# A change to a kernel

A Trainium2 kernel in raw Bass. Each change is traced through the code before it is run; then its result is given, and at the end why.

## The inputs

The reference program's inputs, by name, type and shape:

~~~text
L0_attn_x: float32 [4, 1024, 256]
L0_attn_in_proj_w: float32 [2176, 256]
L0_attn_conv_w: float32 [1024, 1, 4]
L0_attn_conv_b: float32 [1024]
L0_attn_A_param: float32 [16, 64, 64]
L0_attn_ln_w: float32 [1024]
L0_attn_ln_b: float32 [1024]
L0_attn_out_proj_w: float32 [256, 1024]
L0_ffn_router_weight: float32 [16, 256]
L0_ffn_e_bias: float32 [16]
L0_ffn_gate_w: float32 [16, 128, 256]
L0_ffn_up_w: float32 [16, 128, 256]
L0_ffn_down_w: float32 [16, 256, 128]
L0_ffn_sh_gate_w: float32 [256, 256]
L0_ffn_sh_up_w: float32 [256, 256]
L0_ffn_sh_down_w: float32 [256, 256]
~~~

## The kernel

This version passes the check below. Parts that the changes do not touch are left out, as marked.

~~~python
from contextlib import ExitStack
import concourse.bass as bass
from concourse import mybir
P = 128
D = 256
KT = D // P
TOK = 4096
TILE = 512
SUB = TILE // P
NT = TOK // TILE
E = 16
SH = 2
# ... lines 13 to 27 left out
GBUF = 4
# ... lines 29 to 36 left out
TAKEN = -2.0e38
LN_EPS = 1e-5
DI = 1024
CT = DI // P
NST = 64
HALF = P // 2
TAPS = 4
# ... lines 44 to 56 left out
    for par in range(2):
        body(par, par)
    with eng.Fori(1, NT // 2 - 1) as i:
        for par in range(2):
            body(i * 2 + par, par)
    for par in range(2):
        body(NT - 2 + par, par)
def more(t, ahead):
    return not isinstance(t, int) or t + ahead < NT
# ... lines 66 to 88 left out
def ffn_block(nc, ctx, whole, consts, label, src, dst, scratch, w, shared_sems, nth):
    ident, upper, ones_m = consts["ident"], consts["upper"], consts["ones"]
    def sb(name, shape, dt=F32):
        return ctx.enter_context(nc.sbuf_tensor(f"{label}_{name}", shape, dt))
# ... lines 93 to 117 left out
    bias = sb("bias", [P, E])
    later = sb("later", [P, GROUPS])
    half_neg = sb("half_neg", [P, SUB])
# ... lines 121 to 181 left out
    y_in_psum = sem("y_in_psum")
# ... lines 183 to 228 left out
    def _(sp):
# ... lines 230 to 256 left out
        sp.dma_start(bias[:], w["e_bias"].partition_broadcast(P)).then_inc(small_in, 16)
# ... lines 258 to 293 left out
    def _(pool):
        G = nc.gpsimd
        pool.wait_ge(consts["ready"], consts["count"])
        G.memset(half_neg[:], -0.5).then_inc(init_done, 1)
        for g in range(NG):
            G.memset(seg[g][:], 1.0).then_inc(init_done, 1)
        pool.wait_ge(init_done, 1 + NG)
        if fresh:
            G.memset(blank, 0.0).then_inc(init_done, 1)
        for g in range(NG):
            G.memset(seg[g][:, :, 0:1], 0.0).then_inc(init_done, 1)
        pool.wait_ge(init_done, 1 + 2 * NG + fresh)
        def rstd_of(t):
            pool.wait_ge(var_ready, t + 1)
            G.tensor_tensor(rstd[:, t], var[:, t], half_neg[:], ALU.pow).then_inc(rstd_ready, 1)
# ... lines 309 to 345 left out
    def _(act):
        A = nc.scalar
        def normalize(t):
            act.wait_ge(x_in[t], 16)
            act.wait_ge(nbias_ready, t + 1)
            for s in range(SUB):
                A.activation(xn[:, t * SUB + s, :], xin[:, t, s, :], ACT.Identity, bias=nbias[:, t, s:s + 1],
                             scale=rstd[:, t, s:s + 1]).then_inc(xn_ready, 1)
        def take_xT(k):
            act.wait_ge(xT_in_psum, k + 1)
            A.copy(xT[:, k % 2], xT_ps[:, k % 2]).then_inc(xT_ready, 1)
# ... lines 357 to 363 left out
        def silu(j):
# ... lines 365 to 368 left out
            else:
                A.activation(sg[:, j % 2, :], gu_ps[:, j % 2, 0:2 * P], ACT.Silu).then_inc(silu_done, 1)
        def take_y(g, i, yy):
            n = routed_before(g) + i
            act.wait_ge(y_in_psum, yy + 1)
            if n >= YO:
                act.wait_ge(yo_stored[n % YO], 16 * (n // YO))
            A.copy(yo[:, n % YO, :], y_ps[:, yy % 2]).then_inc(y_out, 1)
# ... lines 377 to 397 left out
    def _(dve):
        V = nc.vector
        links = [0]
        def link(ins):
            links[0] += 1
            ins.then_inc(chain, 1)
            dve.wait_ge(chain, links[0])
        def new_chain():
            dve.sem_clear(chain)
            links[0] = 0
        def statistics(t):
            new_chain()
            dve.wait_ge(x_in[t], 16)
            for s in range(SUB):
                link(V.bn_stats(bn[:, s, :], xin[:, t, s, :]))
            for s in range(SUB):
                link(V.bn_aggr(mv[:, t, s, :], bn[:, s, :]))
            V.tensor_scalar(var[:, t], mv[:, t, :, 1], LN_EPS, None, ALU.add).then_inc(var_ready, 1)
        def shift_of(t):
            dve.wait_ge(rstd_ready, t + 1)
            V.scalar_tensor_tensor(out=nbias[:, t], in0=mv[:, t, :, 0], scalar=-1.0, in1=rstd[:, t],
                                   op0=ALU.mult, op1=ALU.mult).then_inc(nbias_ready, 1)
# ... lines 420 to 453 left out
        def route_top_experts(g):
            new_chain()
            seek, found, top8 = by_block(seek_of, g, E + 4), by_block(found_of, g, E + 4), by_block(top8_of, g, 8)
            for s in range(GB[g]):
                ins = V.max(top8[:, s, :], seek[:, s, :])
            link(ins)
            link(V.memset(top8[:, :, 4:8], SENTINEL))
            for s in range(GB[g]):
                ins = V.match_replace(found[:, s, :], top8[:, s, :], seek[:, s, :], TAKEN)
# ... lines 463 to 485 left out
        def place_rows(g):
# ... lines 487 to 492 left out
            for s in range(GB[g]):
                ins = V.max(s8[:, s, :], slot[:, s, :])
# ... lines 495 to 512 left out
        def route_weights(g):
# ... lines 514 to 520 left out
            V.tensor_tensor(wt, wt, tsum.unsqueeze(2).broadcast_to([P, GB[g], E]), ALU.mult).then_inc(weights_ready, 1)
# ... lines 522 to 529 left out
        def gate(j):
            dve.wait_ge(silu_done, j + 1)
            if UNITS[j][0] == "routed":
                V.tensor_tensor(h[:, j % 2, :].rearrange("p (s i) -> p s i", s=2),
                                gu_ps[:, j % 2].rearrange("p (s c) -> p s c", s=2)[:, :, P:2 * P],
                                sg[:, j % 2, :].rearrange("p (s i) -> p s i", s=2), ALU.mult).then_inc(h_ready, 1)
            else:
                V.tensor_tensor(hT[:, j % 4], gu_ps[:, j % 2, 2 * P:4 * P], sg[:, j % 2, :], ALU.mult).then_inc(hT_done[j % 2], 1)
# ... lines 538 to 540 left out
        def take_part(r, yy):
            dve.wait_ge(y_in_psum, yy + 1)
# ... lines 543 to 545 left out
            V.scalar_tensor_tensor(out=part, in0=y_ps[:, yy % 2], scalar=0.5, in1=part,
                                   op0=ALU.mult, op1=ALU.add).then_inc(part_out, 1)
        def combine(g, b):
# ... lines 549 to 554 left out
            for k in range(4):
                ins = V.scalar_tensor_tensor(out=xin[:, n // SUB, n % SUB, :], in0=gbuf[:, n % GBUF, k, :],
# ... lines 557 to 560 left out
            ins.then_inc(combined, 1)
# ... lines 562 to 654 left out
    def _(pe):
# ... lines 656 to 717 left out
        def down(j, yy, experts):
# ... lines 719 to 732 left out
            last.then_inc(y_in_psum, 1)
# ... lines 734 to 785 left out
def attn_block(nc, ctx, whole, consts, label, src, dst, scratch, w, used):
    ident = consts["ident"]
    def sb(name, shape, dt=F32):
        return ctx.enter_context(nc.sbuf_tensor(f"{label}_{name}", shape, dt))
# ... lines 790 to 793 left out
    mm_ps = psum("mm_ps", [P, 2, TILE])
    xu_ps = psum("xu_ps", [P, 2, TILE])
    zy_ps = psum("zy_ps", [P, 2, TILE])
    y_ps = psum("y_ps", [P, 2, TILE])
    xs = sb("xs", [P, 2, CT, TILE])
    win_hi = sb("win_hi", [P, KT, NCOL], F32R)
    win_lo = sb("win_lo", [P, KT, NCOL], F32R)
    wout = sb("wout", [P, CT, 2, D], F32R)
    taps = sb("taps", [P, CT, TAPS])
    vecs = sb("vecs", [P, 3, CT])
    bias_out = sb("bias_out", [P, D])
# ... lines 805 to 810 left out
    half_neg = sb("half_neg", [P, SUB])
    x_ln = sb("x_ln", [P, SUB, D])
    xn = sb("xn", [P, SUB, D])
# ... lines 814 to 817 left out
    xT_hi = sb("xT_hi", [P, 2, KT, TILE], F32R)
    xT_lo = sb("xT_lo", [P, 2, KT, TILE], F32R)
    bc = sb("bc", [P, 2, TILE])
    g = sb("g", [P, 3, TILE])
    g1_hi = sb("g1_hi", [P, 2, TILE], F32R)
    g1_lo = sb("g1_lo", [P, 2, TILE], F32R)
    g23_hi = sb("g23_hi", [P, 2, TILE], F32R)
    g23_lo = sb("g23_lo", [P, 2, TILE], F32R)
# ... lines 826 to 830 left out
    raw = sb("raw", [P, 2, TAPS - 1 + TILE])
    zeros = sb("zeros", [P, TAPS - 1])
    expo = raw[:].rearrange("p a t -> p (a t)")[:, 0:3 * P].rearrange("p (i t) -> p i t", i=3)
    ones = raw[:].rearrange("p a t -> p (a t)")[:, 3 * P:4 * P]
    tap0 = sb("tap0", [P, TILE])
    carry = sb("carry", [P, CT, TAPS - 1])
    X_hi = sb("X_hi", [P, DI], F32R)
    X_lo = sb("X_lo", [P, DI], F32R)
    S = sb("S", [P, DI])
    S_hi = sb("S_hi", [P, DI], F32R)
    S_lo = sb("S_lo", [P, DI], F32R)
    sz = sb("sz", [P, DI])
    yn = sb("yn", [P, DI])
    ybn = sb("ybn", [P, 2, 6])
# ... lines 845 to 850 stand in the diff
    ga = sb("ga", [P, PAIRS])
    gs = sb("gs", [P, PAIRS])
    gx, gb, gc, gh = (S[:, i * P:(i + 1) * P] for i in range(4))
    gbc = S[:, 4 * P:6 * P].rearrange("p (k t) -> p k t", k=2)
    pick = sb("pick", [P, 2])
# ... lines 856 to 863 stand in the diff
    def after(eng, name, count):
        if not isinstance(count, int) or count > 0:
            eng.wait_ge(s[name], count)
    def settle(eng):
        eng.wait_ge(s["init_p"], INIT_P)
# ... lines 869 to 875 left out
    wout_raw = stage[:, KT * NCOL:KT * NCOL + CT * D].rearrange("p (c d) -> p c d", c=CT)
# ... lines 877 to 881 left out
    def _(sp):
        def load_x(t):
            if isinstance(t, int):
# ... lines 885 to 893 left out
        sp.dma_start(rate[0:HALF, :], w["A"][0, :].rearrange("(n o) -> n o", o=1)).then_inc(s["rate_in"], 16)
        sp.dma_start(rate[HALF:P, :], w["A"][0, :].rearrange("(n o) -> n o", o=1)).then_inc(s["rate_in"], 16)
# ... lines 896 to 900 left out
        sp.dma_start(S[:, 0:CT * NST].rearrange("p (j n) -> p j n", n=NST),
                     w["A"].rearrange("(j p) n -> p j n", p=P)).then_inc(s["a_in"], 16)
        sp.dma_start(sz[:, 0:NST], w["A"][0, :].partition_broadcast(P)).then_inc(s["a_in"], 16)
# ... lines 904 to 909 left out
        def tile_of(v, t):
            if isinstance(t, int):
# ... lines 912 to 919 left out
        def store(t):
            settle(sp)
            to = tile_of(dst_v, t)
            sp.wait_ge(s["out_added"], SUB * (t + 1))
            sp.dma_start(to, x_res[:]).then_inc(s["stored"], 16)
        def load_res(t):
# ... lines 926 to 928 left out
            sp.dma_start(x_res[:], of).then_inc(s["res_in"], 16)
        def tile(t, par):
            if more(t, 2):
                load_x(t + 2)
            for q in range(SUB):
# ... lines 934 to 939 left out
                with sp.If(general == 1):
                    settle(sp)
                    sp.wait_ge(s["z_ready"], chunks)
# ... lines 943 to 965 left out
    def _(pool):
        links = [0]
        def link(ins):
            links[0] += 1
            ins.then_inc(s["pchain"], 1)
            pool.wait_ge(s["pchain"], links[0])
        def new_chain():
            pool.sem_clear(s["pchain"])
            links[0] = 0
        G = nc.gpsimd
        made = [0]
        def make(ins):
            made[0] += 1
            ins.then_inc(s["init_p"], 1)
# ... lines 980 to 995 left out
        make(G.affine_select(out=causal[:], in_=causal[:], compare_op=ALU.is_ge, fill=0, base=0, pattern=[[1, P]],
                             channel_multiplier=-1))
        make(G.affine_select(out=pick[:, 0:1], in_=ones[:, 0:1], compare_op=ALU.is_ge, fill=0.0, base=HALF - 1,
                             pattern=[[0, 1]], channel_multiplier=-1))
        make(G.affine_select(out=pick[:, 1:2], in_=ones[:, 0:1], compare_op=ALU.is_ge, fill=0.0, base=-HALF,
                             pattern=[[0, 1]], channel_multiplier=1))
        def rstd_of(t):
            pool.wait_ge(s["var_ready"], t + 1)
            G.tensor_tensor(rstd[:], var[:], half_neg[:], ALU.pow).then_inc(s["rstd_ready"], 1)
        def scale_bc(t, par, parts=range(3)):
            pool.wait_ge(s["bc_copied"], 2 * (t + 1))
            for i in parts:
                k, n = ((0, P), (1, P), (0, HALF))[i]
                G.tensor_tensor(g[0:n, i, :].rearrange("p (q t) -> p q t", q=SUB),
                                bc[0:n, k, :].rearrange("p (q t) -> p q t", q=SUB),
                                tab[0:n, i, :].unsqueeze(1).broadcast_to([n, SUB, P]), ALU.mult).then_inc(s["g_ready"], 1)
        def rest_of_m(t, par):
            pool.wait_ge(s["m_hi_ready"], t + 1)
            G.tensor_tensor(m_lo[:, par], m_full[:], m_hi[:, par].bitcast(F32), ALU.subtract).then_inc(s["m_lo_ready"], 1)
        def first_tap(t, par, j):
            new_chain()
            settle(pool)
            pool.wait_ge(s["raw_ready"], CT * t + j + 1)
            after(pool, "tap0_ready", CT * t + j)
            before = raw[:, j % 2, 0:TAPS - 1]
            end = raw[:, j % 2, TILE:TILE + TAPS - 1]
            if par == 0:
                link(G.tensor_tensor(carry[:, j, :], end, zeros[:], ALU.add))
                link(G.memset(before, 0.0))
            else:
                link(G.tensor_tensor(before, carry[:, j, :], zeros[:], ALU.add))
                link(G.tensor_copy(carry[:, j, :], end))
            if isinstance(t, int) and t == 0 and j % 2:
                pool.sem_inc(s["tap0_ready"], 1)
                return
            link(G.tensor_scalar(tap0[:], raw[:, j % 2, 0:TILE], taps[:, j, 0:1], None, ALU.mult))
            G.tensor_tensor(xs[:, par, j, :], xs[:, par, j, :], tap0[:], ALU.add).then_inc(s["tap0_ready"], 1)
        pool.wait_ge(s["init_a"], 1)
        G.tensor_scalar(rate[:], rate[:], -1.0, -MAX_RATE, ALU.mult, ALU.max).then_inc(s["rate_ready"], 1)
# ... lines 1035 to 1037 left out
        G.tensor_tensor(win_lo[:, :, a:b], win_raw[1][:, :, 0:b - a], win_hi[:, :, a:b].bitcast(F32), ALU.subtract).then_inc(s["w_lo"], 1)
# ... lines 1039 to 1042 left out
        for j in range(CT):
            first_tap(0, 0, j)
# ... lines 1045 to 1047 left out
        pool.wait_ge(s["w_lo_v"], 3)
        pool.wait_ge(s["init_a"], 8)
        first_tap(1, 1, 0)
        pool.wait_ge(s["flag_ready"], 1)
        general = pool.value_load(flag[0:1, 0:1], min_val=0, max_val=1)
        def tile(t, par):
# ... lines 1054 to 1074 stand in the diff
                    first_tap(t + 2, par, 0)
                if q == 1 and more(t, 2):
                    rstd_of(t + 2)
        pairs_of_tiles(pool, tile)
    @block.scalar
    def _(act):
        A = nc.scalar
        act.wait_ge(s["rate_in"], 32)
        A.activation(rate[:], rate[:], ACT.Exp).then_inc(s["init_a"], 1)
        act.wait_ge(s["rate_ready"], 1)
        act.wait_ge(s["init_p"], INIT_P)
        A.activation(tab[:], expo, ACT.Exp, scale=rate[:, 0:1]).then_inc(s["init_a"], 1)
        act.wait_ge(s["init_a"], 2)
        A.mul(tab[0:HALF, 0, HALF:P], ones[0:HALF, 0:HALF], 0.0).then_inc(s["init_a"], 1)
        A.activation(chunk_decay[:], rate[:], ACT.Exp, scale=float(P)).then_inc(s["init_a"], 1)
        for n, (a, b) in enumerate(PIECES):
            act.wait_ge(s[f"w_in{n}"], 16)
            A.copy(win_hi[:, :, a:b], win_raw[n]).then_inc(s["w_hi"], 1)
        def round_xT(t, par):
            act.wait_ge(s["xT_in_psum"], t + 1)
            A.copy(xT_hi[:, par], mm_ps[:]).then_inc(s["xT_hi_ready"], 1)
        def copy_bc(t, par, i):
            act.wait_ge(s["bc_in_psum"], 2 * t + i + 1)
            after(act, "g_ready", 3 * t)
            A.copy(bc[:, i, :], mm_ps[:, i, :]).then_inc(s["bc_copied"], 1)
        def round_g(t, par):
            act.wait_ge(s["g_ready"], 3 * (t + 1))
            A.copy(g1_hi[:, par, :], g[:, 0, :]).then_inc(s["g_hi_ready"], 1)
            A.copy(g23_hi[:, 0, :], g[:, 1, :]).then_inc(s["g_hi_ready"], 1)
            A.copy(g23_hi[0:HALF, 1, :], g[0:HALF, 2, :]).then_inc(s["g_hi_ready"], 1)
        def round_bo(t, par):
            act.wait_ge(s["bo_in_psum"], t + 1)
            A.copy(bo_hi[:, par].rearrange("p q t -> p (q t)"), mm_ps[:, 0, :]).then_inc(s["bo_hi_ready"], 1)
        def round_m(t, par):
            act.wait_ge(s["m_masked"], t + 1)
            A.copy(m_hi[:, par], m_full[:]).then_inc(s["m_hi_ready"], 1)
        def copy_xp(t, par, j):
            act.wait_ge(s["xp_in_psum"], CT * t + j + 1)
            after(act, "conv_done", CT * t + j - 1)
            A.copy(raw[:, j % 2, TAPS - 1:], mm_ps[:, j % 2, :])
            A.activation(xs[:, par, j, :], mm_ps[:, j % 2, :], ACT.Identity, bias=vecs[:, 0, j:j + 1],
                         scale=taps[:, j, TAPS - 1:TAPS]).then_inc(s["raw_ready"], 1)
        def silu_x(t, par, j):
            act.wait_ge(s["conv_done"], CT * t + j + 1)
            A.activation(xs[:, par, j, :], xs[:, par, j, :], ACT.Silu).then_inc(s["xs_ready"], 1)
        def round_ynT(c):
            act.wait_ge(s["yn_in_psum"], c + 1)
            after(act, "out_in_psum", c)
            A.copy(ynT_hi[:].rearrange("p c t -> p (c t)"), zy_ps[:].rearrange("p b t -> p (b t)")).then_inc(s["ynT_hi_ready"], 1)
        def round_X(c):
# ... lines 1125 to 1130 stand in the diff
            A.activation(sz[:], zy_ps[:].rearrange("p b t -> p (b t)"), ACT.Silu).then_inc(s["z_ready"], 1)
        round_xT(0, 0)
        act.wait_ge(s["ga_in"], 16)
        A.activation(ga[:], ga[:], ACT.Exp).then_inc(s["init_a"], 1)
        act.wait_ge(s["init_a"], 5)
        A.activation(ga[:], ga[:], ACT.Exp, scale=-1.0).then_inc(s["init_a"], 1)
        act.wait_ge(s["a_in"], 32)
        A.activation(sz[:, NST:2 * NST], sz[:, 0:NST], ACT.Exp).then_inc(s["init_a"], 1)
# ... lines 1139 to 1143 left out
        copy_xp(0, 0, 0)
        copy_xp(0, 0, 1)
        for j in range(2, CT):
            if j == 2:
                act.wait_ge(s["bias_in_psum"], 1)
                A.copy(bias_out[:], y_ps[:, 0, 0:D]).then_inc(s["init_a"], 1)
            silu_x(0, 0, j - 2)
            copy_xp(0, 0, j)
            if j == 3:
                act.wait_ge(s["init_v"], 2)
                A.copy(wout[:, :, 0, :], wout_raw).then_inc(s["w_hi"], 1)
            if j == 4:
                round_g(0, 0)
        round_bo(0, 0)
        silu_x(0, 0, CT - 2)
        silu_x(0, 0, CT - 1)
        round_m(0, 0)
        round_xT(1, 1)
        round_X(0)
# ... lines 1163 to 1169 stand in the diff
            nx = 1 - par
            for q in range(SUB):
# ... lines 1172 to 1186 stand in the diff
                            settle(act)
                            act.wait_ge(s["gbc_out"], 16 * (t + 1))
                            copy_bc(t + 1, nx, 0)
                        with act.Else():
# ... lines 1191 to 1213 stand in the diff
    def _(dve):
        V = nc.vector
        links = [0]
        def link(ins):
            links[0] += 1
            ins.then_inc(s["chain"], 1)
            dve.wait_ge(s["chain"], links[0])
        def new_chain():
            dve.sem_clear(s["chain"])
            links[0] = 0
        def statistics(t):
            new_chain()
            dve.wait_ge(s["x_in"], 16 * (t + 1))
            for i in range(SUB):
                link(V.bn_stats(bn[:, i, :], x_ln[:, i, :]))
            for i in range(SUB):
                link(V.bn_aggr(mv[:, i, :], bn[:, i, :]))
            V.tensor_scalar(var[:], mv[:, :, 1], LN_EPS, None, ALU.add).then_inc(s["var_ready"], 1)
        def normalize(t):
            dve.wait_ge(s["rstd_ready"], t + 1)
            after(dve, "xT_in_psum", t)
            for i in range(SUB):
                V.tensor_scalar(xn[:, i, :], x_ln[:, i, :], mv[:, i, 0:1], rstd[:, i:i + 1],
                                ALU.subtract, ALU.mult).then_inc(s["xn_ready"], 1)
            dve.wait_ge(s["xn_ready"], SUB * (t + 1))
            V.memset(bn[:, 0, 0:1], 0.0).then_inc(s["ln_read"], 1)
        def rest_of_xT(t, par):
            dve.wait_ge(s["xT_hi_ready"], t + 1)
            V.tensor_tensor(xT_lo[:, par], mm_ps[:], xT_hi[:, par].bitcast(F32), ALU.subtract).then_inc(s["xT_lo_ready"], 1)
        def rest_of_g(t, par):
            dve.wait_ge(s["g_hi_ready"], 3 * (t + 1))
            for i in range(3):
                gh_, gl_, n = ((g1_hi[:, par, :], g1_lo[:, par, :], P), (g23_hi[:, 0, :], g23_lo[:, 0, :], P),
                               (g23_hi[:, 1, :], g23_lo[:, 1, :], HALF))[i]
                V.tensor_tensor(gl_[0:n], g[0:n, i, :], gh_[0:n].bitcast(F32), ALU.subtract).then_inc(s["g_lo_ready"], 1)
        def rest_of_bo(t, par):
            dve.wait_ge(s["bo_hi_ready"], t + 1)
            V.tensor_tensor(bo_lo[:, par].rearrange("p q t -> p (q t)"), mm_ps[:, 0, :],
                            bo_hi[:, par].rearrange("p q t -> p (q t)").bitcast(F32), ALU.subtract).then_inc(s["bo_lo_ready"], 1)
        def mask_m(t, par):
            settle(dve)
            dve.wait_ge(s["m_in_psum"], t + 1)
# ... lines 1256 to 1271 stand in the diff
                            ynT_hi[:].rearrange("p c t -> p (c t)").bitcast(F32), ALU.subtract).then_inc(s["ynT_lo_ready"], 1)
# ... lines 1273 to 1280 stand in the diff
        a, b = PIECES[0]
        dve.wait_ge(s["w_hi"], 1)
        V.tensor_tensor(win_lo[:, :, a:b], win_raw[0], win_hi[:, :, a:b].bitcast(F32), ALU.subtract).then_inc(s["w_lo_v"], 1)
        rest_of_xT(0, 0)
        a, b = SPLIT[1]
        dve.wait_ge(s["w_hi"], 2)
        V.tensor_tensor(win_lo[:, :, a:b], win_raw[1][:, :, a:b], win_hi[:, :, a:b].bitcast(F32), ALU.subtract).then_inc(s["w_lo_v"], 1)
        new_chain()
# ... lines 1289 to 1296 left out
        V.tensor_tensor(flag_f[:, 0:1], flag_f[:, 0:1], flag_f[:, 1:2], ALU.add).then_inc(s["init_v"], 1)
        dve.wait_ge(s["flag_sum"], 1)
        V.tensor_scalar(flag[:], zy_ps[:, 0, 0:1], 0.5, None, ALU.is_gt).then_inc(s["flag_ready"], 1)
        statistics(1)
        normalize(1)
        for j in range(CT):
            if j == 2:
                dve.wait_ge(s["bias_in_psum"], 1)
                V.tensor_tensor(wout_raw, wout_raw, vecs[:, 1, :].unsqueeze(2).broadcast_to([P, CT, D]),
                                ALU.mult).then_inc(s["init_v"], 1)
            if j == 5:
                dve.wait_ge(s["w_hi"], 3)
                V.tensor_tensor(wout[:, :, 1, :], wout_raw, wout[:, :, 0, :].bitcast(F32), ALU.subtract).then_inc(s["w_lo_v"], 1)
            convolve(0, 0, j)
            if j == 5:
                rest_of_g(0, 0)
        rest_of_bo(0, 0)
        mask_m(0, 0)
        rest_of_xT(1, 1)
        dve.wait_ge(s["flag_ready"], 1)
        general = dve.value_load(flag[0:1, 0:1], min_val=0, max_val=1)
        def rest_of_X(c):
            dve.wait_ge(s["X_hi_ready"], c + 1)
# ... lines 1320 to 1325 stand in the diff
                c = SUB * t + q
                start = isinstance(c, int) and c == 0
                first = par == 0 and q == 0
                if not start:
                    rest_of_ynT(c - 1)
                with dve.If(general == 1):
                    new_chain()
# ... lines 1333 to 1339 left out
                    with dve.Fori(0, PAIRS) as pair:
# ... lines 1341 to 1343 left out
                        V.tensor_tensor(gx, gx, gb, ALU.mult).then_inc(s["gchain"], 1)
                        dve.wait_ge(s["gchain"], 1)
                        V.tensor_tensor_scan(gh, ga[:, bass.ds(pair, 1)].broadcast_to([P, P]), gx,
                                             gs[:, bass.ds(pair, 1)], ALU.mult, ALU.add).then_inc(s["gchain"], 1)
# ... lines 1348 to 1350 left out
                        V.tensor_tensor(gh, gh, gc, ALU.mult).then_inc(s["gh_ready"], 1)
                    V.memset(flag_f[:, 1:2], 0.0).then_inc(s["S_ready"], 1)
                    settle(dve)
                    dve.wait_ge(s["S_ready"], c + 1)
                with dve.Else():
                    dve.wait_ge(s["u_in_psum"], c + 1)
                    after(dve, "S_lo_ready", c)
                    u = xu_ps[:].rearrange("p b t -> p (b t)")
                    if first:
                        V.tensor_copy(S[:], u).then_inc(s["S_ready"], 1)
# ... lines 1361 to 1401 stand in the diff
    @block.tensor
    def _(pe):
        def product(out, w_hi, w_lo, x_hi, x_lo, start, stop):
            nc.tensor.matmul(out, w_hi, x_hi, start=start, stop=False)
            nc.tensor.matmul(out, w_hi, x_lo, start=False, stop=False)
            return nc.tensor.matmul(out, w_lo, x_hi, start=False, stop=stop)
        def transpose_xn(t):
            pe.wait_ge(s["xn_ready"], SUB * (t + 1))
            after(pe, "raw_ready", CT * t)
            for k in range(KT):
                for i in range(SUB):
                    last = nc.tensor.transpose(mm_ps[:, k, i * P:(i + 1) * P], xn[:, i, k * P:(k + 1) * P], ident[:])
            last.then_inc(s["xT_in_psum"], 1)
# ... lines 1415 to 1419 left out
        def project_bc(t, par):
            for i, col in enumerate((COL_BC, COL_CB)):
                if isinstance(t, int) and t == 0:
                    pe.wait_ge(s["xT_lo_ready"], 1)
                else:
                    pe.wait_ge(s["raw_ready"], CT * t + i + 1)
                project(mm_ps[:, i, :], col, par).then_inc(s["bc_in_psum"], 1)
# ... lines 1427 to 1429 left out
        def decays(t, par):
            pe.wait_ge(s["raw_ready"], CT * t + (CT if isinstance(t, int) and t == 0 else 6))
            pe.wait_ge(s["g_lo_ready"], 3 * (t + 1))
            for q in range(SUB):
                last = nc.tensor.transpose(mm_ps[:, 0, q * P:(q + 1) * P], g[:, 1, q * P:(q + 1) * P], ident[:])
            last.then_inc(s["bo_in_psum"], 1)
            for q in range(SUB):
                a = q * P
                for blk in range(2):
                    b_hi = g1_hi[0:HALF, par, a:a + P] if blk == 0 else g23_hi[0:HALF, 1, a:a + P]
                    b_lo = g1_lo[0:HALF, par, a:a + P] if blk == 0 else g23_lo[0:HALF, 1, a:a + P]
                    t0 = a + blk * HALF
                    last = product(mm_ps[:, 1, t0:t0 + HALF], b_hi, b_lo, g23_hi[0:HALF, 0, t0:t0 + HALF],
                                   g23_lo[0:HALF, 0, t0:t0 + HALF], True, True)
            last.then_inc(s["m_in_psum"], 1)
        def transpose_yn(c):
            pe.wait_ge(s["z_ready"], min(c + 2, SUB * NT) if isinstance(c, int) else c + 2)
            pe.wait_ge(s["yn_ready"], c + 1)
            for j in range(CT):
                last = nc.tensor.transpose(zy_ps[:, j // SUB, (j % SUB) * P:(j % SUB + 1) * P], yn[:, j * P:(j + 1) * P], ident[:])
            last.then_inc(s["yn_in_psum"], 1)
        def project_out(c):
# ... lines 1452 to 1459 stand in the diff
        def project_z(c, par, q, n):
            if n == 0:
                after(pe, "ynT_lo_ready", c - 1)
            col = COL_Z + n * TILE
            for k in range(KT):
                xh, xl = xT_hi[:, par, k, q * P:(q + 1) * P], xT_lo[:, par, k, q * P:(q + 1) * P]
                last = product(zy_ps[:, n, :], xh, xl, win_hi[:, k, col:col + TILE], win_lo[:, k, col:col + TILE],
                               k == 0, k == KT - 1)
            if n == 1:
                last.then_inc(s["z_in_psum"], 1)
        def transpose_x(t, c, par, q):
            if q == 0:
# ... lines 1472 to 1480 stand in the diff
        pe.wait_ge(consts["ident_ready"], consts["ident_count"])
        transpose_xn(0)
        pe.wait_ge(s["w_lo_v"], 1)
        project_bc(0, 0)
        pe.wait_ge(s["w_lo_v"], 2)
# ... lines 1486 to 1493 left out
        for j in range(CT):
            last = nc.tensor.matmul(y_ps[:, 0, 0:D], vecs[:, 2, j:j + 1].broadcast_to([P, P]), wout_raw[:, j, :],
# ... lines 1496 to 1499 left out
        decays(0, 0)
# ... lines 1501 to 1504 left out
        project_z(0, 0, 0, 0)
        transpose_x(0, 0, 0, 0)
        project_z(0, 0, 0, 1)
# ... lines 1508 to 1512 left out
        def tile(t, par):
            nx = 1 - par
            for q in range(SUB):
                c = SUB * t + q
                start = isinstance(c, int) and c == 0
# ... lines 1518 to 1520 left out
                pe.wait_ge(s["X_lo_ready"], c + 1)
                with pe.If(general == 1):
                    nc.tensor.matmul(xu_ps[:, 0, 0:2], ident[:], pick[:], start=True, stop=True).then_inc(s["u_in_psum"], 1)
                with pe.Else():
                    if q == 0:
                        pe.wait_ge(s["bo_lo_ready"], t + 1)
                    for n in range(2):
                        cols = slice(n * TILE, (n + 1) * TILE)
# ... lines 1529 to 1536 stand in the diff
                        pe.wait_ge(s["gh_ready"], 1)
                        pe.sem_clear(s["gh_ready"])
                        nc.tensor.matmul(y_ps[:].rearrange("p b t -> p (b t)")[:, bass.ds(pair * 2, 2)], gh, pick[:],
                                         start=True, stop=True).then_inc(s["pair_done"], 1)
                    nc.tensor.matmul(y_ps[:, 1, TILE - 2:TILE], gh, pick[:], start=True, stop=True).then_inc(s["y_in_psum"], 1)
                with pe.Else():
                    if q == 0:
                        pe.wait_ge(s["m_lo_ready"], t + 1)
                    if not first:
                        pe.wait_ge(s["S_lo_ready"], c)
                    for n in range(2):
                        cols = slice(n * TILE, (n + 1) * TILE)
                        last = product(y_ps[:, n, :], m_hi[:, par, q, :], m_lo[:, par, q, :], X_hi[:, cols], X_lo[:, cols],
                                       True, first)
                        if not first:
                            ca = slice(q * P, (q + 1) * P)
# ... lines 1553 to 1576 stand in the diff
                    if q == 1:
                        project_x(t + 1, nx, 5, "raw_ready", CT * (t + 1) + 4)
                    if q == 2:
                        project_x(t + 1, nx, 7, "m_masked", t + 2)
                if q == 3 and more(t, 2):
                    project_x(t + 2, par, 1, "xT_lo_ready", t + 3)
        pairs_of_tiles(pe, tile)
        transpose_yn(SUB * NT - 1)
        project_out(SUB * NT - 1)
def program(nc, x, in_proj, out_proj, conv_w, conv_b, ln_w, ln_b, A, A_pairs, gate_up, down, router, e_bias, out):
    def scratch(name, shape):
        return nc.dram_tensor(name, shape, F32, kind="Internal").ap()
    x1, x2 = scratch("x1", [TOK, D]), scratch("x2", [TOK, D])
    ffn_w = dict(gate_up=gate_up, down=down, router=router, e_bias=e_bias)
    attn_w = dict(in_proj=in_proj, out_proj=out_proj, conv_w=conv_w, conv_b=conv_b, ln_w=ln_w, ln_b=ln_b, A=A,
                  A_pairs=A_pairs)
    with ExitStack() as whole:
# ... lines 1594 to 1599 left out
        def step(ins):
            steps[0] += 1
            ins.then_inc(ready, 1)
# ... lines 1603 to 1616 left out
        rows = dict(xg=[scratch(f"xg{g}", [2 * RP[g] * P, D]) for g in range(2)],
                    yg=[scratch(f"yg{g}", [2 * RP[g] * P, D]) for g in range(NG)])
# ... lines 1619 to 1621 left out
        with ExitStack() as ctx:
            attn_block(nc, ctx, whole, consts, "at", x1, x2,
                       dict(x_rows=scratch("x_rows", [DI, P]), bc_rows=scratch("bc_rows", [2, P, 2, TILE])), attn_w,
# ... lines 1625 to 1627 left out
def kernel(**inputs):
# ... lines 1629 to 1642 left out
    arrays = dict(
# ... lines 1644 to 1650 left out
        A=i[attn + "A_param"].reshape(DI, NST),
# ... lines 1652 to 1666 left out
~~~

## The check

Each version is built for the chip and then run in the instruction-level simulator with its race detector on. The run must end, and the outputs must be finite and agree with the reference within bounds. A version can fail by a data race, a semaphore race, a deadlock, NaN or inf, wrong values, a read of memory that it has not written, or a refusal by the build. The simulator fills memory that was never written with NaN and refuses most reads of bytes that still belong to an earlier tile.

## Change 1, to the kernel above

~~~diff
--- before.py
+++ after.py
@@ -845,6 +845,8 @@
     ymv = sb("ymv", [P, 2])
     yvar = sb("yvar", [P, 1])
     yrstd = sb("yrstd", [P, 1])
+    yneg = sb("yneg", [P, 1])
+    ynb = sb("ynb", [P, 1])
     ynT_hi = sb("ynT_hi", [P, CT, P], F32R)
     ynT_lo = sb("ynT_lo", [P, CT, P], F32R)
     x_res = sb("x_res", [P, SUB, D])
@@ -856,8 +858,8 @@
     names = """rate_ready w_in0 w_in1 small_in rate_in a_in ga_in w_out w_hi w_lo w_lo_v init_p init_v init_a x_in ln_read var_ready rstd_ready
         xn_ready xT_in_psum xT_hi_ready xT_lo_ready bc_in_psum bc_copied g_ready g_hi_ready g_lo_ready bo_in_psum
         bo_hi_ready bo_lo_ready m_in_psum m_masked m_hi_ready m_lo_ready xp_in_psum raw_ready tap0_ready conv_done
-        xs_ready X_in_psum X_hi_ready X_lo_ready z_in_psum z_ready y_in_psum y_gated yvar_ready yrstd_ready yn_ready
-        yn_in_psum ynT_hi_ready ynT_lo_ready out_in_psum half_added out_added u_in_psum S_ready S_hi_ready S_lo_ready
+        xs_ready X_in_psum X_hi_ready X_lo_ready z_in_psum z_ready y_in_psum y_gated yvar_ready ynb_ready yn_ready
+        yn_in_psum ynT_hi_ready ynT_lo_ready out_in_psum out_added u_in_psum S_ready S_hi_ready S_lo_ready
         res_in res_biased stored chain pchain flag_sum flag_ready bias_in_psum
         gx_out gbc_out gbc_in gx_in gh_ready pair_done gchain""".split()
     s = {n: sem(n) for n in names}
@@ -1054,21 +1056,24 @@
             nx = 1 - par
             for q in range(SUB):
                 c = SUB * t + q
-                if more(t, 1):
-                    first_tap(t + 1, nx, 2 * q + 1)
                 if q == 1:
                     pool.wait_ge(s["res_in"], 16 * (t + 1))
                     G.tensor_tensor(x_res[:], x_res[:], bias_out[:].unsqueeze(1).broadcast_to([P, SUB, D]),
                                     ALU.add).then_inc(s["res_biased"], 1)
+                if more(t, 1):
+                    first_tap(t + 1, nx, 2 * q + 1)
                 with pool.If(general == 0):
                     pool.wait_ge(s["S_hi_ready"], c + 1)
                     G.tensor_tensor(S_lo[:], S[:], S_hi[:].bitcast(F32), ALU.subtract).then_inc(s["S_lo_ready"], 1)
+                new_chain()
+                settle(pool)
+                pool.wait_ge(s["yvar_ready"], c + 1)
+                link(G.tensor_tensor(yrstd[:], yvar[:], half_neg[:, 0:1], ALU.pow))
+                G.tensor_tensor(ynb[:], yneg[:], yrstd[:], ALU.mult).then_inc(s["ynb_ready"], 1)
                 if q == 0 and more(t, 1):
                     scale_bc(t + 1, nx)
                 if q == 3 and more(t, 1):
                     rest_of_m(t + 1, nx)
-                pool.wait_ge(s["yvar_ready"], c + 1)
-                G.tensor_tensor(yrstd[:], yvar[:], half_neg[:, 0:1], ALU.pow).then_inc(s["yrstd_ready"], 1)
                 if q < SUB - 1 and more(t, 1):
                     first_tap(t + 1, nx, 2 * q + 2)
                 if q == SUB - 1 and more(t, 2):
@@ -1125,6 +1130,9 @@
             act.wait_ge(s["X_in_psum"], c + 1)
             after(act, "y_in_psum", c)
             A.copy(X_hi[:], xu_ps[:].rearrange("p b t -> p (b t)")).then_inc(s["X_hi_ready"], 1)
+        def normalize_y(c):
+            act.wait_ge(s["ynb_ready"], c + 1)
+            A.activation(yn[:], yn[:], ACT.Identity, bias=ynb[:, 0:1], scale=yrstd[:, 0:1]).then_inc(s["yn_ready"], 1)
         def silu_z(c):
             act.wait_ge(s["z_in_psum"], c + 1)
             after(act, "y_gated", c)
@@ -1163,7 +1171,6 @@
         silu_z(0)
         act.wait_ge(s["w_lo_v"], 3)
         copy_xp(1, 1, 0)
-        copy_xp(1, 1, 1)
         act.wait_ge(s["flag_ready"], 1)
         general = act.value_load(flag[0:1, 0:1], min_val=0, max_val=1)
         def tile(t, par):
@@ -1172,15 +1179,15 @@
                 c = SUB * t + q
                 if not (isinstance(c, int) and c == 0):
                     round_ynT(c - 1)
-                if q == 3 and more(t, 2):
-                    round_xT(t + 2, par)
+                if more(t, 1):
+                    copy_xp(t + 1, nx, 2 * q + 1)
                 with act.If(general == 0):
                     act.wait_ge(s["y_in_psum"], c + 1)
                     act.wait_ge(s["S_ready"], c + 1)
                     A.copy(S_hi[:], S[:]).then_inc(s["S_hi_ready"], 1)
+                if q == 3 and more(t, 2):
+                    round_xT(t + 2, par)
                 if more(t, 1):
-                    if q == 1:
-                        round_g(t + 1, nx)
                     silu_x(t + 1, nx, 2 * q)
                     if q == 0:
                         with act.If(general == 1):
@@ -1191,23 +1198,30 @@
                             settle(act)
                             copy_bc(t + 1, nx, 0)
                         copy_bc(t + 1, nx, 1)
+                    if q == 1:
+                        round_g(t + 1, nx)
                     if q == 2:
                         round_bo(t + 1, nx)
-                if q < SUB - 1 and more(t, 1):
-                    copy_xp(t + 1, nx, 2 * q + 2)
-                if q == SUB - 1 and more(t, 2):
-                    copy_xp(t + 2, par, 0)
-                if more(t, 1):
-                    silu_x(t + 1, nx, 2 * q + 1)
-                    if q == 2:
-                        round_m(t + 1, nx)
-                if q < SUB - 1 or more(t, 1):
-                    round_X(c + 1)
-                    silu_z(c + 1)
-                if q < SUB - 1 and more(t, 1):
-                    copy_xp(t + 1, nx, 2 * q + 3)
-                if q == SUB - 1 and more(t, 2):
-                    copy_xp(t + 2, par, 1)
+                if q < SUB - 1:
+                    normalize_y(c)
+                    if more(t, 1):
+                        copy_xp(t + 1, nx, 2 * q + 2)
+                        round_X(c + 1)
+                        silu_z(c + 1)
+                        silu_x(t + 1, nx, 2 * q + 1)
+                        if q == 2:
+                            round_m(t + 1, nx)
+                    else:
+                        round_X(c + 1)
+                        silu_z(c + 1)
+                else:
+                    if more(t, 2):
+                        copy_xp(t + 2, par, 0)
+                    if more(t, 1):
+                        silu_x(t + 1, nx, 2 * q + 1)
+                        silu_z(c + 1)
+                        round_X(c + 1)
+                    normalize_y(c)
         pairs_of_tiles(act, tile)
         round_ynT(SUB * NT - 1)
     @block.vector
@@ -1256,16 +1270,19 @@
             after(dve, "m_lo_ready", t)
             V.copy_predicated(m_full[:], causal[:].unsqueeze(1).broadcast_to([P, SUB, P]),
                               mm_ps[:, 1, :].rearrange("p (q t) -> p q t", q=SUB)).then_inc(s["m_masked"], 1)
-        def convolve(t, par, j):
+        def convolve(t, par, j, since=1, to=TAPS - 1):
             new_chain()
             dve.wait_ge(s["tap0_ready"], CT * t + j + 1)
             acc = xs[:, par, j, :]
-            for k in range(0 if isinstance(t, int) and t == 0 and j % 2 else 1, TAPS - 1):
+            if isinstance(t, int) and t == 0 and j % 2:
+                since = 0
+            for k in range(since, to):
                 ins = V.scalar_tensor_tensor(out=acc, in0=raw[:, j % 2, k:k + TILE], scalar=taps[:, j, k:k + 1], in1=acc,
                                              op0=ALU.mult, op1=ALU.add)
                 if k < TAPS - 2:
                     link(ins)
-            ins.then_inc(s["conv_done"], 1)
+                else:
+                    ins.then_inc(s["conv_done"], 1)
         def rest_of_ynT(c):
             dve.wait_ge(s["ynT_hi_ready"], c + 1)
             V.tensor_tensor(ynT_lo[:].rearrange("p c t -> p (c t)"), zy_ps[:].rearrange("p b t -> p (b t)"),
@@ -1273,8 +1290,6 @@
         def add_out(t, c, q):
             dve.wait_ge(s["out_in_psum"], c + 1)
             dve.wait_ge(s["res_biased"], t + 1)
-            V.tensor_tensor(x_res[:, q, :], xu_ps[:, 0, D:2 * D], x_res[:, q, :], ALU.add).then_inc(s["half_added"], 1)
-            dve.wait_ge(s["half_added"], c + 1)
             V.tensor_tensor(x_res[:, q, :], xu_ps[:, 0, 0:D], x_res[:, q, :], ALU.add).then_inc(s["out_added"], 1)
         statistics(0)
         normalize(0)
@@ -1320,6 +1335,15 @@
             V.tensor_tensor(X_lo[:], xu_ps[:].rearrange("p b t -> p (b t)"), X_hi[:].bitcast(F32),
                             ALU.subtract).then_inc(s["X_lo_ready"], 1)
         rest_of_X(0)
+        convolve(1, 1, 0)
+        def statistics_y(c):
+            new_chain()
+            dve.wait_ge(s["y_gated"], c + 1)
+            link(V.bn_stats(ybn[:, 0, :], yn[:, 0:TILE]))
+            link(V.bn_stats(ybn[:, 1, :], yn[:, TILE:2 * TILE]))
+            link(V.bn_aggr(ymv[:], ybn[:]))
+            V.tensor_scalar(yneg[:], ymv[:, 0:1], -1.0, None, ALU.mult)
+            V.tensor_scalar(yvar[:], ymv[:, 1:2], LN_EPS, None, ALU.add).then_inc(s["yvar_ready"], 1)
         def tile(t, par):
             nx = 1 - par
             for q in range(SUB):
@@ -1361,41 +1385,46 @@
                     else:
                         V.scalar_tensor_tensor(out=S[:], in0=S[:], scalar=chunk_decay[:, 0:1], in1=u,
                                                op0=ALU.mult, op1=ALU.add).then_inc(s["S_ready"], 1)
-                if more(t, 1):
-                    convolve(t + 1, nx, 2 * q)
-                if q == 3 and more(t, 2):
-                    rest_of_xT(t + 2, par)
-                new_chain()
                 dve.wait_ge(s["y_in_psum"], c + 1)
                 dve.wait_ge(s["z_ready"], c + 1)
                 after(dve, "yn_in_psum", c)
                 V.tensor_tensor(yn[:], y_ps[:].rearrange("p b t -> p (b t)"), sz[:], ALU.mult).then_inc(s["y_gated"], 1)
-                if q == 2 and more(t, 1):
-                    rest_of_bo(t + 1, nx)
-                    mask_m(t + 1, nx)
-                if more(t, 1):
-                    convolve(t + 1, nx, 2 * q + 1)
-                new_chain()
-                dve.wait_ge(s["y_gated"], c + 1)
-                link(V.bn_stats(ybn[:, 0, :], yn[:, 0:TILE]))
-                if not start:
-                    if q:
+                if q < SUB - 1:
+                    if q == 2 and more(t, 1):
+                        rest_of_bo(t + 1, nx)
+                    statistics_y(c)
+                    if q == 2 and more(t, 1):
+                        mask_m(t + 1, nx)
+                    if q == 1:
                         add_out(t, c - 1, q - 1)
-                    else:
+                    if more(t, 1):
+                        convolve(t + 1, nx, 2 * q + 1)
+                    if q == 0 and not start:
                         add_out(t - 1, c - 1, SUB - 1)
-                link(V.bn_stats(ybn[:, 1, :], yn[:, TILE:2 * TILE]))
-                link(V.bn_aggr(ymv[:], ybn[:]))
-                V.tensor_scalar(yvar[:], ymv[:, 1:2], LN_EPS, None, ALU.add).then_inc(s["yvar_ready"], 1)
-                dve.wait_ge(s["yrstd_ready"], c + 1)
-                V.tensor_scalar(yn[:], yn[:], ymv[:, 0:1], yrstd[:, 0:1], ALU.subtract, ALU.mult).then_inc(s["yn_ready"], 1)
-                if q < SUB - 1 or more(t, 1):
+                    if q == 2:
+                        add_out(t, c - 1, q - 1)
                     rest_of_X(c + 1)
-                if q == 1 and more(t, 1):
-                    rest_of_g(t + 1, nx)
-                if q == 1 and more(t, 2):
-                    statistics(t + 2)
-                if q == 2 and more(t, 2):
-                    normalize(t + 2)
+                    if q == 0 and more(t, 2):
+                        statistics(t + 2)
+                    if q == 1 and more(t, 1):
+                        rest_of_g(t + 1, nx)
+                    if q == 2 and more(t, 2):
+                        normalize(t + 2)
+                    if more(t, 1):
+                        convolve(t + 1, nx, 2 * q + 2)
+                else:
+                    if more(t, 1):
+                        convolve(t + 1, nx, 2 * q + 1, 1, 2)
+                    if more(t, 2):
+                        rest_of_xT(t + 2, par)
+                    add_out(t, c - 1, q - 1)
+                    if more(t, 1):
+                        convolve(t + 1, nx, 2 * q + 1, 2)
+                    statistics_y(c)
+                    if more(t, 1):
+                        rest_of_X(c + 1)
+                    if more(t, 2):
+                        convolve(t + 2, par, 0)
         pairs_of_tiles(dve, tile)
         rest_of_ynT(SUB * NT - 1)
         add_out(NT - 1, SUB * NT - 1, SUB - 1)
@@ -1452,8 +1481,8 @@
             pe.wait_ge(s["ynT_lo_ready"], c + 1)
             pe.wait_ge(s["S_ready"], min(c + 2, SUB * NT) if isinstance(c, int) else c + 2)
             for j in range(CT):
-                nc.tensor.matmul(xu_ps[:, 0, :], ynT_hi[:, j, :], wout[:, j].rearrange("p h d -> p (h d)"),
-                                 start=(j == 0), stop=False)
+                for i in range(2):
+                    nc.tensor.matmul(xu_ps[:, 0, 0:D], ynT_hi[:, j, :], wout[:, j, i, :], start=(j == 0 and i == 0), stop=False)
                 last = nc.tensor.matmul(xu_ps[:, 0, 0:D], ynT_lo[:, j, :], wout[:, j, 0, :], start=False,
                                         stop=(j == CT - 1))
             last.then_inc(s["out_in_psum"], 1)
@@ -1472,9 +1501,9 @@
                 pe.wait_ge(s["xs_ready"], CT * (t + 1))
             if isinstance(c, int) and c < 2:
                 after(pe, "S_ready", c)
-            else:
-                pe.wait_ge(s["out_added"], c - 1)
-            for j in range(CT):
+            for j in tuple(range(2, CT)) + (0, 1):
+                if j == 0 and not (isinstance(c, int) and c < 2):
+                    pe.wait_ge(s["out_added"], c - 1)
                 last = nc.tensor.transpose(xu_ps[:, j // SUB, (j % SUB) * P:(j % SUB + 1) * P],
                                            xs[:, par, j, q * P:(q + 1) * P], ident[:])
             last.then_inc(s["X_in_psum"], 1)
@@ -1529,8 +1558,6 @@
                         last = product(xu_ps[:, n, :], bo_hi[:, par, q, :], bo_lo[:, par, q, :], X_hi[:, cols], X_lo[:, cols],
                                        True, True)
                     last.then_inc(s["u_in_psum"], 1)
-                if q == 3 and more(t, 2):
-                    transpose_xn(t + 2)
                 after(pe, "y_gated", c)
                 with pe.If(general == 1):
                     with pe.Fori(0, PAIRS) as pair:
@@ -1553,24 +1580,31 @@
                             last = product(y_ps[:, n, :], g1_hi[HALF:P, par, ca], g1_lo[HALF:P, par, ca],
                                            S_hi[HALF:P, cols], S_lo[HALF:P, cols], False, True)
                     last.then_inc(s["y_in_psum"], 1)
+                if q == 0 and more(t, 1):
+                    project_bc(t + 1, nx)
+                if q == 2 and more(t, 1):
+                    decays(t + 1, nx)
+                if q == 3 and more(t, 2):
+                    transpose_xn(t + 2)
+                if not start:
+                    project_out(c - 1)
                 if more(t, 1):
                     if q == 0:
-                        project_bc(t + 1, nx)
                         project_x(t + 1, nx, 2, "bc_copied", 2 * (t + 1) + 1)
                     if q == 1:
                         project_x(t + 1, nx, 4, "raw_ready", CT * (t + 1) + 3)
                     if q == 2:
-                        decays(t + 1, nx)
                         project_x(t + 1, nx, 6, "bo_lo_ready", t + 2)
                 if q == 3 and more(t, 2):
                     project_x(t + 2, par, 0, "xT_lo_ready", t + 3)
-                if not start:
-                    project_out(c - 1)
-                nt, npar, nq = (t, par, q + 1) if q < SUB - 1 else (t + 1, nx, 0)
-                if q < SUB - 1 or more(t, 1):
-                    project_z(c + 1, npar, nq, 0)
-                    transpose_x(nt, c + 1, npar, nq)
-                    project_z(c + 1, npar, nq, 1)
+                if q < SUB - 1:
+                    project_z(c + 1, par, q + 1, 0)
+                    transpose_x(t, c + 1, par, q + 1)
+                    project_z(c + 1, par, q + 1, 1)
+                elif more(t, 1):
+                    project_z(c + 1, nx, 0, 0)
+                    project_z(c + 1, nx, 0, 1)
+                    transpose_x(t + 1, c + 1, nx, 0)
                 if more(t, 1):
                     if q == 0:
                         project_x(t + 1, nx, 3, "bc_copied", 2 * (t + 1) + 2)
~~~

### Trace

**Step 1. The diff in order.**
- New SBUF `yneg`, `ynb` [P,1]. Semaphores `yrstd_ready` and `half_added` go, `ynb_ready` comes.
- Pool: the bias add on `x_res` goes before `first_tap`; a linked `pow` into `yrstd`, then `ynb`, before `scale_bc` and `rest_of_m`.
- ACT: `normalize_y` writes `yn` in place; prologue `copy_xp(1, 1, 1)` goes; the tile order changes.
- DVE: `convolve` gets `since`, `to`; `add_out` is one add from `xu_ps[:, 0, 0:D]`; new `statistics_y`; prologue `convolve(1, 1, 0)`; the tile order changes.
- PE: `project_out` uses three matmuls of width D; `transpose_x` goes j = 2..7, 0, 1, with the `out_added` wait at j = 0; `transpose_xn`, `project_bc`, `decays`, `project_out` and the q = 3 z/x order move.

**Step 2. The new statistics operands.** `yneg` is written by a DVE instruction with no increment, and the next one carries `yvar_ready`. Does Pool's wait cover `yneg`? The VectorE queue is strict FIFO, and neither op reads the other's output. Both read `ymv`, which `link(V.bn_aggr(ymv[:], ybn[:]))` has closed. Pool reads `half_neg` after `settle`, and links `yrstd` before `ynb` reads it. All operands are SBUF, so GpSimd may take them. For a later overwrite: at chunk c, DVE waits `yn_in_psum` >= c, behind `yn_ready` c and `ynb_ready` c. That protects `yneg`, `ynb`, `yrstd` and `yn` together.

**Step 3. `normalize_y` arithmetic.** ACTIVATE gives scale*x + bias, hence yn*rstd - mean*rstd. ACT waits `ynb_ready`, behind `yvar_ready`, behind both `bn_stats` reads of `yn`. The in-place write is safe and the value is right.

**Step 4. Convolution counts.** The prologue does tile 1, j = 0. In tile 0, q = 0 does j = 1, 2; q = 1 does 3, 4; q = 2 does 5, 6; q = 3 does 7, then j = 0 of tile 2. All eight are there. The split j = 7: k = 1 has `k < TAPS - 2` and is linked; the second call has k = 2 and raises `conv_done` once. Clearing `chain` between them follows a completed wait. `since = 0` arises only for tile 0's odd j, called with the defaults.

**Step 5. ACT and PE order, tile 0, q = 0.** ACT's `copy_xp(1, 1, 1)` opens the chunk and brings `raw_ready` to 10, which `project_bc(1, 1)` needs for i = 1. Then `copy_bc` runs, `project_x` 2 passes on `bc_copied` 3, `normalize_y(0)` waits on DVE's `statistics_y(0)`, which lies before `convolve(1, 1, 1)`. Then `copy_xp` 2 needs `conv_done` 9, given in the prologue. No cycle. The calls before tile 0 that project j = 1 are in left-out lines; their PE side was not altered by the diff.

**Step 6. A middle tile, q = 2.** PE `decays(t+1)` needs `raw_ready` CT(t+1)+6, given by `copy_xp` 5 at the chunk's start, and `g_lo_ready` from q = 1. DVE's `rest_of_bo` precedes `statistics_y`; ACT's `round_bo` precedes `normalize_y`. `mask_m` needs only PE's products, issued before `project_out(c-1)`. Then `add_out(c-1)` releases `transpose_x`, `round_X`, `rest_of_X`. It proceeds.

**Step 7. q = 3 and the last tile.** `transpose_xn(t+2)` needs `raw_ready` CT(t+2), from ACT's opening `copy_xp` 7. `round_xT` then lets DVE `rest_of_xT` pass, `add_out`, and the end of convolution 7. ACT `silu_x` 7 lets `transpose_x` through its `xs_ready` wait. PE emits both z halves before x; ACT runs `silu_z` before `round_X`, which agrees. In the last tile all t+1 work is skipped and `normalize_y(c)` still runs each chunk. Pool at q = 1 waits `res_in`, which follows the q = 0 `add_out`; the SP lines between are left out, so that part is not fully shown.

**Step 8. `project_out`.** hi·w0, hi·w1 and lo·w0 all accumulate in columns 0:256 with one `start` at j = 0, i = 0. This equals the former two-half sum, so dropping `half_added` leaves the value right. `S_ready` guards the former u data.

**Step 9. `transpose_x` against `add_out`.** A bank is 512 fp32. `xu_ps` [P, 2, 512] takes two banks. j // SUB is 0 for j = 0..3, so j = 2 and 3 write bank 0, columns 256..511. `add_out` reads bank 0, columns 0..255. The bytes are disjoint; is anything ordering the two accesses?

Take c = 4t+1 of a middle tile. PE issues `project_out(c-1)` and raises `out_in_psum` to c. It then runs `project_x` 4, `project_z(c+1, ..., 0)` and `transpose_x(t, c+1, ...)`. The z wait is `ynT_lo_ready` >= c, given by `rest_of_ynT(c-1)` early in DVE's chunk. The q of the transpose is 2, so the `xs_ready` wait is absent. `project_x` 4 waits `raw_ready` CT(t+1)+3, from ACT's j = 2 copy of the previous chunk. None comes from DVE's `add_out(t, c-1, 0)`, whose own wait is `out_in_psum` >= c.

The wait naming it, `out_added` >= c, now comes at j == 0, after six transposes. So j = 2 and 3 write bank 0 on all four quadrants while VectorE may be reading bank 0.

**Step 10. Can an earlier use rescue it?** At c = 4t, `add_out(t - 1, c - 1, SUB - 1)` comes after `statistics_y` and `convolve(t+1, nx, 1)`, so it is late while PE needs only `bc_copied` before the transposes. The same gap is there. `u_in_psum` and `S_ready` concern the chunk's earlier S update, not this add. The Trainium skill's page "PSUM — Partial Sum Buffer" says a TensorE write and a VectorE read in one bank and quadrant collide even at disjoint columns, with an error and wrong data, and that guarding goes by bank × quadrant. The old full wait before j = 0 in natural order supplied that guard.

**Step 11. Other same-bank pairs.** `rest_of_bo` reads `mm_ps` bank 0 while the m products write bank 1. `project_x` 6 waits `bo_lo_ready` and `project_x` 7 waits `m_masked`. `transpose_yn` waits for `z_ready`. These stay apart.

**Step 12. Weighing.** The chains, counts and arithmetic close, and no cycle shows. One fault remains: transposes j = 2, 3 into bank 0 of `xu_ps`, unordered with `add_out`'s read of it. Bytes do not overlap, so the expected failure depends on the detector working by bank, which the check's wording on bank conflicts suggests. The forecast is a data race of the PSUM bank kind; should detection be only by bytes, the version would pass.

Verdict before the run: it fails with a data race (chance of passing: 39 in 100).

### Result

The version failed with a data race.

~~~text
PsumBankConflict: PSUM bank conflict (core 0): DVE READ(at_xu_ps) and the earlier PE WRITE(at_xu_ps) both use PSUM bank 2, partitions 0-31, and nothing orders them: the earlier instruction is PE instruction #1698 and engine DVE is only synchronized with PE instructions through #1684.
Prior Instruction I-15721 :  PE Matmult out=[dt.float32@at_xu_ps_set+384:[[1024, 128], [1, 128]]] in=[dt.float32@ident_set:[[128, 128], [1, 128]], dt.float32@at_xs_set+1792:[[8192, 128], [1, 128]]] start_tensor_calc=True stop_tensor_calc=True is_transpose=True tile_size=(128, 128) tile_position=(0, 0) 
Current Instruction I-13471 : DVE TensorTensor wait:S[at_res_biased]>=1 out=[dt.float32@at_x_res_set:[[1024, 128], [1, 256]]] in=[dt.float32@at_xu_ps_set:[[1024, 128], [1, 256]], dt.float32@at_x_res_set:[[1024, 128], [1, 256]]] op=AluOpType.add  update:S[at_out_added]++1
~~~

## Trying a fix

Step 9 found it. The PE write at `at_xu_ps_set+384` is transpose j = 3 for chunk 2 (`at_xs_set+1792` is 3·512 + 2·128); the DVE read is `add_out(0, 0, 0)`. Bank 0 of `xu_ps` holds j = 0..3, so all four need the `out_added` wait before them, while j = 4..7 need not.

~~~diff
--- before.py
+++ after.py
@@ -1502,5 +1502,5 @@
             if isinstance(c, int) and c < 2:
                 after(pe, "S_ready", c)
-            for j in tuple(range(2, CT)) + (0, 1):
+            for j in tuple(range(SUB, CT)) + tuple(range(SUB)):
                 if j == 0 and not (isinstance(c, int) and c < 2):
                     pe.wait_ge(s["out_added"], c - 1)
~~~

Transposes 4 to 7 still start early, in the second bank of `xu_ps`. The wait at j = 0 then precedes every transpose into the bank that `add_out` reads. All eight are still made, and the last carries `X_in_psum`. No wait is added or moved across another block's work, so no new cycle arises. The remaining risk is a second fault hidden by this early stop at chunk 1, perhaps around `x_res` or in left-out lines. Chance of passing: 85 in 100.

The patched version passed the check.

The run confirms that, with the `out_added` wait before all of j = 0..3, the check finds no fault; the patched version was not run on a chip. The patch cures the fault: every transpose into the bank that `add_out` reads now comes after that read. It gives up the early start of j = 2 and 3 only, and j = 4..7 still run ahead.

## Why change 1 failed

The deciding rule is one bank and quadrant, not one byte range. The skill page "PSUM — Partial Sum Buffer" measures TensorE-write against VectorE-access collisions even at disjoint columns, with an error and wrong data. The old loop was protected because it took the `out_added` wait before any transpose. A chip would be harmed whenever the two accesses overlap in time (not run).

The trace in hindsight. The forecast was right, and step 9 decided it, with the same chunk pattern (c = 4t+1, here t = 0) and bank. Step 6 is false in "`mask_m` needs only PE's products": it also has `after(dve, "m_lo_ready", t)`, called with t+1, met by Pool's `rest_of_m` in the previous tile's q = 3, or in the prologue on left-out lines. Step 6 is also false in saying that `add_out(c-1)` releases `transpose_x`: in the failing version it released only j = 0 and 1, while j = 2..7 came before the `out_added` wait. At c = 4t+2, with t+1 work left, `add_out(t, c-1, 1)` comes after `convolve(t+1, nx, 5)`, and after `project_out` PE needs only `bo_lo_ready` and `ynT_lo_ready` from earlier in DVE's chunk, so the same gap stood there, and steps 9 and 10 did not list it. Step 12 is also false in saying that the check's wording on bank conflicts suggests a detector by bank: the check as printed names data races and does not mention banks. The result settles step 12's doubt: the checker works by bank. Steps 5 and 7 rested partly on left-out lines (the prologue projections and the SP `res_in` order). The patched version differs from the failing one only in the transpose order and passed, so the simulator found no fault there. Step 10's second gap, at c = 4t, and the one at c = 4t+2 are the same fault, also removed.

To carry over. When a PSUM wait is moved inside a loop so that some iterations run ahead of it, compute the bank of each early iteration and check that no other engine's read or write that is not ordered against it lies in that bank and quadrant, even at other columns.
